# A change to a kernel

A Trainium2 kernel in Tile for eight cores. Each change is traced through the code before it is run; then its result is given, and at the end why.

## The inputs

From the reference program:

~~~python
kernel_name = 'mk_conv_preact_d1_conv_nchw128_79d41f'
_drawn_inputs = setup_float32
def setup_float32(seed: int = 0):
    np.random.seed(seed)
    _w = jnp.asarray
    def _rec_inputs():
        import jax
        import jax.numpy as jnp
        _gk = jax.random.key(0)
        x = -8.268e-05 + 0.9999 * jax.random.normal(jax.random.fold_in(_gk, 1), (8, 128, 224, 224), jnp.float32)
        return x
    x = _rec_inputs()
    def _L0_conv_setup():
        import jax, jax.numpy as jnp
        import numpy as np
        WS = 7
        NUM_HEADS = 4
        key = jax.random.key(0)
        k1, k2, k3 = jax.random.split(key, 3)
        B, C, H, W = (8, 128, 224, 224)
        x = jax.random.normal(k1, (B, C, H, W), dtype=jnp.float32)
        w_qkv = jax.random.normal(k2, (3 * C, C), dtype=jnp.float32) * C ** (-0.5)
        w_proj = jax.random.normal(k3, (C, C), dtype=jnp.float32) * C ** (-0.5)
        return {'x': x, 'w_qkv': w_qkv, 'w_proj': w_proj}
    _L0_conv_all = _L0_conv_setup()
    _L0_conv_in = {k: v for k, v in _L0_conv_all.items() if k in ('w_qkv', 'w_proj', )}
    del _L0_conv_all
    return {
        "x": x,
        "L0_conv_w_qkv": _L0_conv_in["w_qkv"],
        "L0_conv_w_proj": _L0_conv_in["w_proj"],
    }
def setup_float32(seed=0):
    import zlib
    import numpy as np
    out = dict(_drawn_inputs(seed))
    spreads = {}
    factors = {}
    for name, (base, spread) in spreads.items():
        noise = np.random.default_rng([zlib.crc32(name.encode()), seed]).standard_normal(out[name].shape)
        drawn = base * np.exp(spread * noise) if base else spread * noise
        out[name] = jnp.asarray(drawn.astype(out[name].dtype))
    for name, factor in factors.items():
        out[name] = (out[name] * factor).astype(out[name].dtype)
    return out
def setup_inputs():
    return {k: jnp.asarray(v).astype(jnp.bfloat16) for k, v in setup_float32(0).items()}
~~~

## The kernel

This version passes the check below.

~~~python
import concourse.tile as tile
from concourse import mybir
from concourse.libnrt import PhysicalAddress, logical_to_physical_core_id
from concourse.kernels.custom_comms.operand import get_peer_info
from concourse.masks import make_identity
BF = mybir.dt.bfloat16
F32 = mybir.dt.float32
AF = mybir.ActivationFunctionType
ALU = mybir.AluOpType
AX = mybir.AxisListType
ET = mybir.EngineType
N_CORES = 8
WS = 7
NT = WS * WS
HEADS = 4
SCALE = 32.0 ** -0.5
EPS = 1e-5
LIFT = 2.0 ** 20
SAFE = 1e17
ARMS = 256
NSTG = 3
NX = 7
LOOK = 4
def input_shard_spec():
    return {"x": (None, None, ("core_a", "core_b", "hbm"), None)}
def kernel(tc, ins, outs):
    nc = tc.nc
    out = outs[0]
    x = ins["x"]
    w_qkv = ins["L0_conv_w_qkv"]
    w_proj = ins["L0_conv_w_proj"]
    B, C, HL, W = x.shape
    RPI = HL // WS
    WPR = W // WS
    TOK = WS * W
    UT = TOK // 2
    QT = TOK // 4
    UPI = 2 * RPI
    NU = B * UPI
    groups = [list(range(N_CORES))]
    pid = nc.sync.partition_id()
    nc.scalar.preload_act_table_set("natural_log_exp_and_others")
    with (
        tc.sbuf_pool(name="const", bufs=1) as cp,
        tc.sbuf_pool(name="xs", bufs=NX) as xp,
        tc.sbuf_pool(name="stat", bufs=2) as stp,
        tc.sbuf_pool(name="w2", bufs=2) as w2,
        tc.sbuf_pool(name="w1", bufs=1) as w1,
        tc.sbuf_pool(name="w4", bufs=4) as w4,
        tc.psum_pool(name="pg", bufs=4) as psG,
    ):
        def load_x(b, after=None, pieces=1, t=None, which=None):
            if t is None:
                t = xp.tile([128, HL * W], BF, name="xs")
            xv = x[b].rearrange("c h w -> c (h w)")
            n = HL * W // pieces
            for i in range(pieces) if which is None else which:
                d = nc.sync.dma_start(out=t[:, i * n:(i + 1) * n], in_=xv[:, i * n:(i + 1) * n])
                if after is not None:
                    tc.add_manual_dep(d.ins, after.ins.name, mybir.DependencyInfo(mybir.DependencyClass.Sync, mybir.DependencyReason.DATA), reason="the statistics exchange goes first")
            return t
        strips = {0: load_x(0, pieces=4)}
        wraw = cp.tile([128, 4, 128], BF, name="wraw")
        nc.sync.dma_start(out=wraw[:, 0:3, :], in_=w_qkv[:, :].rearrange("(t o) c -> o t c", t=3))
        nc.sync.dma_start(out=wraw[:, 3, :], in_=w_proj[:, :])
        if B > 1:
            strips[1] = load_x(1, pieces=2, which=[0])
        ident = cp.tile([128, 128], BF, name="ident")
        make_identity(nc, ident[:])
        negid = cp.tile([128, 128], BF, name="negid")
        nc.gpsimd.tensor_scalar(out=negid[:], in0=ident[:], scalar1=-1.0, scalar2=None, op0=ALU.mult)
        gg = cp.tile([128, 128], F32, name="gg")
        nc.gpsimd.memset(gg[:], 1.0 / 32.0)
        gv = gg[:].rearrange("p (g c) -> p g c", c=4)
        nc.gpsimd.affine_select(out=gv, in_=gv, pattern=[[-4, 32], [0, 4]], compare_op=ALU.is_ge, fill=0.0, base=0, channel_multiplier=1)
        nc.gpsimd.affine_select(out=gv, in_=gv, pattern=[[4, 32], [0, 4]], compare_op=ALU.is_ge, fill=0.0, base=3, channel_multiplier=-1)
        ones = cp.tile([128, 1], F32, name="ones")
        nc.gpsimd.memset(ones[:], 1.0)
        epst = cp.tile([128, 1], F32, name="epst")
        nc.vector.memset(epst[:], EPS)
        wT = cp.tile([128, 4, 128], BF, name="wT")
        wps = psG.tile([128, 2, 512], F32, name="g")[:, 0, :]
        for i in range(4):
            nc.tensor.matmul(wps[:, i * 128:(i + 1) * 128], lhsT=wraw[:, i, :], rhs=ident[:], start=True, stop=True)
        nc.scalar.activation(wT[:, 0:3, :].rearrange("p a b -> p (a b)"), wps[:, 0:384], AF.Copy)
        nc.scalar.activation(wT[:, 3, :], wps[:, 384:512], AF.Copy, scale=1.0 / LIFT)
        xhs = [cp.tile([128, WPR // 2, 64], BF, name=f"xh{i}") for i in range(LOOK + 1)]
        kss = [cp.tile([128, UT + 16], BF, name=f"ks{i}") for i in range(2)]
        for padded in xhs:
            nc.gpsimd.memset(padded[:, :, NT:64], 0.0)
        for padded in kss:
            nc.gpsimd.memset(padded[:, UT:UT + 16], 0.0)
        stg = [cp.tile([128, N_CORES - 1, TOK], BF, name=f"stg{i}") for i in range(NSTG)]
        everys = [cp.tile([128, N_CORES, 2], F32, name=f"every{b}") for b in range(B)]
        allf = cp.tile([128, N_CORES, 2], F32, name="allf")
        affine = {}
        bsts = {}
        NBN = 14
        BW = HL * W // NBN
        def stats_part(b, i0, i1):
            if b >= B:
                return
            if b not in bsts:
                bst = stp.tile([128, NBN, 6], F32, name="bst")
                bsts[b] = bst
            for i in range(i0, i1):
                nc.vector.bn_stats(bsts[b][:, i, :], strips[b][:, i * BW:(i + 1) * BW])
        def moments(mv):
            s2 = stp.tile([128, 2], F32, name="s2")
            nc.vector.tensor_copy(s2[:, 0:1], mv[:, 0:1])
            nc.vector.scalar_tensor_tensor(out=s2[:, 1:2], in0=mv[:, 0:1], scalar=mv[:, 0:1], in1=mv[:, 1:2], op0=ALU.mult, op1=ALU.add)
            return s2
        def stats_first():
            t = strips[0]
            n = HL * W
            w = n // 16
            on_act = ((4, 8), (12, 13))
            on_dve = (0, 1, 2, 3, 8, 9, 10, 11, 13, 14, 15)
            share = len(on_dve) / 16
            bst = stp.tile([128, len(on_dve), 6], F32, name="bst0")
            for k, q in enumerate(on_dve):
                nc.vector.bn_stats(bst[:, k, :], t[:, q * w:(q + 1) * w])
            junk = w2.tile([128, HEADS, QT], BF, name="e")[:].rearrange("p h c -> p (h c)")
            acc = stp.tile([128, 2, 2], F32, name="acc0")
            for k, (lo, hi) in enumerate(on_act):
                m = (hi - lo) * w
                nc.scalar.activation(junk[:, 0:m], t[:, lo * w:hi * w], AF.Copy, scale=1.0 / n, accum_out=acc[:, k, 0:1])
                nc.scalar.activation(junk[:, 0:m], t[:, lo * w:hi * w], AF.Square, scale=n ** -0.5, accum_out=acc[:, k, 1:2])
            both = stp.tile([128, 2], F32, name="both")
            nc.vector.tensor_tensor(out=both[:], in0=acc[:, 0, :], in1=acc[:, 1, :], op=ALU.add)
            mv = stp.tile([128, 2], F32, name="mv")
            nc.vector.bn_aggr(mv[:], bst[:])
            s2 = moments(mv)
            nc.vector.scalar_tensor_tensor(out=s2[:], in0=s2[:], scalar=share, in1=both[:], op0=ALU.mult, op1=ALU.add)
            bsts[0] = s2
        def stats_moments(b):
            mv = stp.tile([128, 2], F32, name="mv")
            nc.vector.bn_aggr(mv[:], bsts[b][:])
            bsts[b] = moments(mv)
        def stats_send(b):
            every = everys[b]
            inc = cc.remote_dma_broadcast_einops(every[:], bsts[b][:], remote_sem=cc.sems[b], repeat="R p f -> S p R f")
            cc.wait_inc(cc.sems[b], inc, acquire=[every[:]])
            return cc.last_trigger
        def stats_groups(b, spare=None):
            if b >= B:
                return
            if spare is None:
                spare = psG.tile([128, 2, 512], F32, name="g")
            gp = spare[:, 1, 0:2 * N_CORES]
            nc.tensor.matmul(gp, lhsT=gg[:], rhs=everys[b][:].rearrange("p r f -> p (r f)"), start=True, stop=True)
            bsts[b] = gp
        def stats_sums(b):
            if b >= B:
                return
            tot = cp.tile([128, 2], F32, name=f"tot{b}")
            nc.vector.tensor_reduce(out=tot[:], in_=bsts[b].rearrange("p (r f) -> p f r", f=2), op=ALU.add, axis=AX.X)
            var = stp.tile([128, 1], F32, name="var")
            nc.vector.scalar_tensor_tensor(out=var[:], in0=tot[:, 0:1], scalar=tot[:, 0:1], in1=tot[:, 1:2], op0=ALU.mult, op1=ALU.subtract)
            nc.vector.tensor_scalar(out=var[:], in0=var[:], scalar1=0.0, scalar2=None, op0=ALU.min)
            bsts[b] = tot, var
        def stats_rstd(b):
            if b >= B:
                return
            tot, var = bsts[b]
            rstd = cp.tile([128, 1], F32, name=f"rstd{b}")
            lnv = stp.tile([128, 1], F32, name="lnv")
            nc.scalar.activation(lnv[:], var[:], AF.Ln, bias=epst[:], scale=-1.0)
            bsts[b] = tot, rstd, lnv
        def stats_exp(b):
            if b >= B:
                return
            tot, rstd, lnv = bsts[b]
            nc.scalar.activation(rstd[:], lnv[:], AF.Exp, scale=-0.5)
            affine[b] = tot, rstd
        def stats_bias(b):
            if b >= B:
                return
            tot, rstd = affine[b]
            bias = cp.tile([128, 1], F32, name=f"bias{b}")
            nc.vector.scalar_tensor_tensor(out=bias[:], in0=tot[:, 0:1], scalar=-1.0, in1=rstd[:], op0=ALU.mult, op1=ALU.mult)
            affine[b] = rstd, bias
        def stats_step(t):
            for m, i0, i1 in parts.get(t, ()):
                stats_part(m, i0, i1)
                if i1 == NBN:
                    stats_moments(m)
        def keep_warm(n):
            spare = psG.tile([128, 2, 512], F32, name="g")
            for _ in range(n):
                nc.tensor.matmul(spare[:, 0, :], lhsT=ident[:], rhs=strips[0][:, 0:512], start=True, stop=True)
        U = {}
        def where(t):
            b, q = divmod(t, UPI)
            r, u = divmod(q, 2)
            return b, r, u
        def unit_view(ap, r, u):
            return ap[:, r * TOK:(r + 1) * TOK].rearrange("p (i w j) -> p w i j", i=WS, j=WS)[:, u * (WPR // 2):(u + 1) * (WPR // 2), :, :]
        def norm(t, eng):
            if t >= NU:
                return
            b, r, u = where(t)
            rstd, bias = affine[b]
            xh = xhs[t % (LOOK + 1)]
            eng.tensor_scalar(out=xh[:, :, 0:NT].rearrange("p w (i j) -> p w i j", j=WS), in0=unit_view(strips[b], r, u), scalar1=rstd[:], scalar2=bias[:], op0=ALU.mult, op1=ALU.add)
            U[t] = {"xh": xh}
        def qk_tile(t, which):
            d = U[t]
            nm = ("qs", "ks")[which]
            tl = kss[t % 2] if which else w2.tile([128, UT], BF, name=nm)
            d[nm] = tl
            g = psG.tile([128, 2, 512], F32, name="g")
            for q in range(2):
                nc.tensor.matmul(g[:, q, 0:QT], lhsT=wT[:, which, :], rhs=d["xh"][:, 8 * q:8 * q + 8, 0:NT], start=True, stop=True)
            return tl[:, 0:UT].rearrange("p (a b) -> p a b", a=2), g[:, :, 0:QT]
        def v_tile(t):
            d = U[t]
            d["vt"] = w4.tile([128, 8, 128], BF, name="vt")
            g = psG.tile([128, 2, 512], F32, name="g")
            for q in range(2):
                for p in range(4):
                    w0 = (q * 4 + p) * 2
                    nc.tensor.matmul(g[:, q, p * 128:(p + 1) * 128], lhsT=d["xh"][:, w0:w0 + 2, :].rearrange("p w n -> p (w n)"), rhs=wT[:, 2, :], start=True, stop=True)
            return d["vt"][:].rearrange("p (q a) b -> p q (a b)", q=2), g[:]
        def ev_both(pair, split):
            o, i = (a.rearrange("p a b -> p (a b)") for a in pair)
            one = ev_act((o[:, 0:split], i[:, 0:split]))
            if split == 1024:
                return
            two = ev_dve((o[:, split:], i[:, split:]))
            tc.declare_no_dep(two.ins, one.ins, reason="the two halves of a tile")
        flags = cp.tile([128, 2, NU], F32, name="flags")
        def ev_act(pair):
            return nc.scalar.activation(pair[0], pair[1], AF.Copy)
        def ev_dve(pair):
            return nc.vector.tensor_copy(pair[0], pair[1])
        def scores(t, hp, exact=False):
            d = U[t]
            S = psG.tile([128, 2, 512], F32, name="g")
            for p in range(8):
                for j in range(2):
                    w0 = (p * 2 + j) * NT
                    for hh in range(2):
                        h = 2 * hp + hh
                        nc.tensor.matmul(S[64 * j:64 * j + 64, hh, p * NT:(p + 1) * NT], lhsT=d["ks"][32 * h:32 * h + 32, w0:w0 + 64], rhs=d["qs"][32 * h:32 * h + 32, w0:w0 + NT], start=(p == 0 or not exact), stop=not exact, skip_group_check=exact)
            d["S%d" % hp] = S
        def shift_by_max(t):
            d = U[t]
            m2 = w2.tile([128, 2, QT], BF, name="o")
            for hp in range(2):
                nc.vector.tensor_reduce(out=m2[:, hp, :], in_=d["S%d" % hp][:, :, 0:QT].rearrange("p h c -> p c h"), op=ALU.max, axis=AX.X)
            mx = w1.tile([128, QT], BF, name="rr")
            nc.vector.tensor_tensor(out=mx[:], in0=m2[:, 0, :], in1=m2[:, 1, :], op=ALU.max)
            for hp in range(2):
                for hh in range(2):
                    nc.tensor.matmul(d["S%d" % hp][:, hh, 0:QT], lhsT=negid[:], rhs=mx[:], start=False, stop=True, skip_group_check=True)
        def exp(t, hp):
            d = U[t]
            if hp == 0:
                d["e"] = w2.tile([128, HEADS, QT], BF, name="e")
            nc.scalar.activation(d["e"][:, 2 * hp:2 * hp + 2, :], d["S%d" % hp][:, :, 0:QT], AF.Exp, scale=SCALE)
        def dsum(t):
            d = U[t]
            D = psG.tile([128, 2, 512], F32, name="g")
            for h in range(HEADS):
                nc.tensor.matmul(D[:, 0, 0:QT], lhsT=ident[:], rhs=d["e"][:, h, :], start=(h == 0), stop=(h == HEADS - 1))
            d["D"] = D
        def recip(t, check=True):
            d = U[t]
            ld = w1.tile([128, QT], F32, name="ld")
            nc.scalar.activation(ld[:], d["D"][:, 0, 0:QT], AF.Ln, scale=1.0 / LIFT)
            rr = w1.tile([128, QT], BF, name="rr")
            nc.scalar.activation(rr[:], ld[:], AF.Exp, scale=-1.0, **(dict(accum_out=flags[:, 0, t:t + 1]) if check else {}))
            if check:
                junk = w1.tile([128, QT], BF, name="junk")
                nc.vector.tensor_scalar(out=junk[:], in0=rr[:], scalar1=1.0, scalar2=None, op0=ALU.mult, op1=ALU.min, accum_out=flags[:, 1, t:t + 1])
            d["rr"] = rr
            d["ld"] = ld
        def amul(t):
            d = U[t]
            a = w2.tile([128, HEADS, QT], BF, name="a")
            nc.vector.tensor_tensor(out=a[:], in0=d["e"][:], in1=d["rr"][:, None, :].to_broadcast([128, HEADS, QT]), op=ALU.mult)
            d["a"] = a
        def av(t):
            d = U[t]
            g = psG.tile([128, 2, 512], F32, name="g")
            for p in range(8):
                for h in range(HEADS):
                    for j in range(2):
                        nc.tensor.matmul(g[32 * h:32 * h + 32, j, p * NT:(p + 1) * NT], lhsT=d["vt"][64 * j:64 * j + NT, p, 32 * h:32 * h + 32], rhs=d["a"][64 * j:64 * j + NT, h, p * NT:(p + 1) * NT], start=True, stop=True, tile_position=(64 * j, 32 * h))
            d["av"] = g
        def oevac(t):
            d = U[t]
            o = w2.tile([128, 2, QT], BF, name="o")
            nc.scalar.activation(o[:], d["av"][:, :, 0:QT], AF.Copy)
            d["o"] = o
        def outp(t):
            b, r, u = where(t)
            d = U[t]
            g = psG.tile([128, 2, 512], F32, name="g")
            for j in range(2):
                nc.tensor.matmul(g[:, j, 0:QT], lhsT=wT[:, 3, :], rhs=d["o"][:, j, :], start=True, stop=True)
            d["pp"] = g
        def outadd(t):
            b, r, u = where(t)
            g = U[t]["pp"]
            for j in range(2):
                xv = unit_view(strips[b], r, u)[:, j::2, :, :]
                nc.vector.tensor_tensor(out=xv, in0=g[:, j, 0:QT].rearrange("p (w i j) -> p w i j", i=WS, j=WS), in1=xv, op=ALU.add)
        def peers(arm):
            rk = arm.logical % N_CORES
            base = arm.logical - rk
            return rk, [PhysicalAddress.from_phys(logical_to_physical_core_id(base + q, arm.node_id_4), node_id=arm.node_id_4) for q in range(N_CORES)]
        def mine_of(i):
            b, r = divmod(i, RPI)
            return strips[b][:, r * TOK:(r + 1) * TOK]
        halves = ((0, 3), (3, N_CORES - 1))
        token = cp.tile([1, 2, 2 * NSTG], F32, name="token")
        def store(i, gated=False):
            b, r = divmod(i, RPI)
            nc.sync.dma_start(out=out[b, :, r * WS:(r + 1) * WS, :].rearrange("c i w -> c (i w)"), in_=mine_of(i))
            for h, (lo, hi) in enumerate(halves):
                if gated:
                    k = 2 * (i % NSTG) + h
                    nc.sync.dma_start(out=token[:, 1, k:k + 1], in_=token[:, 0, k:k + 1])
                nc.sync.dma_start(
                    out=out[b].rearrange("c (k h) w -> c k (h w)", k=N_CORES)[:, 1 + lo:1 + hi, r * TOK:(r + 1) * TOK],
                    in_=stg[i % NSTG][:, lo:hi, :],
                )
        def ship(i):
            mine = mine_of(i)
            st = stg[i % NSTG]
            recv = cc.sems[B + 1 + i % NSTG]
            go = cc.sems[B + 1 + NSTG + i % NSTG]
            for arm in tc.SwitchCoreId([ET.Pool, ET.SP], n=ARMS):
                rk, at = peers(arm)
                me = arm.pa
                if rk == 0:
                    inc = sum(get_peer_info(at[q], me).peer_dma_mask.bit_count() for q in range(1, N_CORES))
                    gated = 0 < i <= B * RPI - NSTG
                    if gated:
                        release(i - 1, arm.pa, at, 2 * (i % NSTG))
                    cc.wait_inc(recv, inc, acquire=[st[:]])
                    store(i, gated)
                else:
                    if i >= NSTG:
                        cc.wait_inc(go, 1, acquire_for_writing=[], block_collective=True)
                    z = at[0]
                    cc.remote_dma(st[:, rk - 1, :], mine, remote_sem=recv, pid=z.pnc, routing_id=z.rid, dma_engine_mask=get_peer_info(me, z).peer_dma_mask)
        def release(i, me, at, k):
            st = stg[i % NSTG]
            go = cc.sems[B + 1 + NSTG + i % NSTG]
            done = cc.sems[B + 1 + 2 * NSTG]
            for h, (lo, hi) in enumerate(halves):
                for q in range(1 + lo, 1 + hi):
                    mask = get_peer_info(me, at[q]).peer_dma_mask
                    cc.remote_sem_update(go, pid=at[q].pnc, routing_id=at[q].rid, dma_engine_mask=mask & -mask, release=[st[:, lo:hi, :]], local_sem=done)
                nc.gpsimd.memset(token[:, 0, k + h:k + h + 1], 1.0)
        def settle():
            done = cc.sems[B + 1 + 2 * NSTG]
            for arm in tc.SwitchCoreId([ET.Pool], n=ARMS):
                if arm.logical % N_CORES == 0:
                    cc.wait_inc(done, (B * RPI - NSTG) * (N_CORES - 1), block_collective=True)
        def ship_alone(i):
            b, r = divmod(i, RPI)
            mine = mine_of(i)
            st = stg[i % NSTG]
            with tc.collective(replica_groups=groups, shared_outs=[st[:]], sems=1, alternate_barrier_sems=True) as cc:
                (recv,) = cc.sems
                for arm in tc.SwitchCoreId([ET.Pool], n=ARMS):
                    rk, at = peers(arm)
                    me = arm.pa
                    if rk == 0:
                        inc = sum(get_peer_info(at[q], me).peer_dma_mask.bit_count() for q in range(1, N_CORES))
                        cc.wait_entry_barrier(synchronizes=[st[:]])
                        cc.wait_inc(recv, inc, acquire=[st[:]])
                    else:
                        z = at[0]
                        cc.remote_dma(st[:, rk - 1, :], mine, remote_sem=recv, pid=z.pnc, routing_id=z.rid, dma_engine_mask=get_peer_info(me, z).peer_dma_mask)
            with tc.If(pid == 0):
                store(i)
        def flags_local():
            worst = stp.tile([128, 2], F32, name="worst")
            nc.vector.tensor_reduce(out=worst[:, 0:1], in_=flags[:, 0, :], op=ALU.max, axis=AX.X)
            nc.vector.tensor_reduce(out=worst[:, 1:2], in_=flags[:, 1, :], op=ALU.min, axis=AX.X)
            fine = stp.tile([128, 2], F32, name="fine")
            nc.vector.tensor_scalar(out=fine[:, 0:1], in0=worst[:, 0:1], scalar1=SAFE, scalar2=None, op0=ALU.is_le)
            nc.vector.tensor_scalar(out=fine[:, 1:2], in0=worst[:, 1:2], scalar1=1.0 / SAFE, scalar2=None, op0=ALU.is_ge)
            return fine
        def flags_send(fine):
            inc = cc.remote_dma_broadcast_einops(allf[:], fine[:], remote_sem=cc.sems[B], repeat="R p f -> S p R f")
            cc.wait_inc(cc.sems[B], inc, acquire=[allf[:]])
        def flags_count(allf):
            low = stp.tile([128, 1], F32, name="low")
            nc.vector.tensor_reduce(out=low[:], in_=allf[:].rearrange("p r f -> p (r f)"), op=ALU.min, axis=AX.X)
            cnt = psG.tile([128, 2, 512], F32, name="g")
            nc.tensor.matmul(cnt[0:1, 0, 0:1], lhsT=ones[:], rhs=low[:], start=True, stop=True)
            good = stp.tile([1, 1], mybir.dt.int32, name="good")
            nc.vector.tensor_copy(good[:], cnt[0:1, 0, 0:1])
            _, vals = nc.values_load_multi_w_load_instructions(good[0:1, 0:1], min_val=0, max_val=128, skip_runtime_bounds_check_because="a count of 128 partitions")
            return vals[0]
        parts = {}
        def plan(m, first, counts):
            i = 0
            for k, n in enumerate(counts):
                if n and m < B:
                    parts.setdefault(first + k, []).append((m, i, i + n))
                i += n
        plan(1, 0, (4, 4, 3))
        parts = {t: [(m, i0 + 3, i1 + 3) for m, i0, i1 in v] for t, v in parts.items()}
        for m in range(2, B):
            plan(m, 3 + 7 * (m - 2), (2,) * 7 if m > 2 else (3, 3, 2, 2, 2, 2))
        with tc.collective(replica_groups=groups, shared_outs=[t[:] for t in everys + stg + [allf]], sems=B + 2 + 2 * NSTG) as cc, tc.manual_schedule():
            stats_first()
            trig = stats_send(0)
            if B > 1:
                load_x(1, after=trig, pieces=2, t=strips[1], which=[1])
            for b in range(2, min(B, NX)):
                strips[b] = load_x(b, after=trig)
            keep_warm(6)
            stats_groups(0)
            stats_sums(0)
            stats_rstd(0)
            stats_exp(0)
            stats_bias(0)
            keep_warm(7)
            norm(0, nc.vector)
            for t in range(1, LOOK):
                norm(t, nc.gpsimd)
            ev_act(qk_tile(0, 0))
            ke = qk_tile(0, 1)
            one = ev_dve((ke[0][:, 0, :], ke[1][:, 0, :]))
            two = ev_act((ke[0][:, 1, :], ke[1][:, 1, :]))
            tc.declare_no_dep(two.ins, one.ins, reason="the two halves of a tile")
            keep_warm(2)
            scores(0, 0)
            scores(0, 1)
            stats_part(1, 0, 3)
            exp(0, 0)
            qe = qk_tile(1, 0)
            exp(0, 1)
            ev_act(qe)
            ev_dve(qk_tile(1, 1))
            vz = v_tile(0)
            dsum(0)
            ev_both(vz, 512)
            recip(0)
            ev_both(v_tile(1), 512)
            amul(0)
            for t in range(NU + 2):
                b, q8 = divmod(t, UPI)
                cur = t < NU
                pre = t + 2 < NU
                pv = 0 <= t - 1 < NU
                pp = 0 <= t - 2 < NU
                if q8 == 6 and cur and b > 0 and b + NX - 1 < B:
                    strips[b + NX - 1] = load_x(b + NX - 1)
                if cur and t > 0:
                    exp(t, 0)
                    exp(t, 1)
                if pv and t > 1:
                    amul(t - 1)
                if q8 == 4 and cur:
                    stats_bias(b + 1)
                if t == NU:
                    fine = flags_local()
                if pre:
                    ev_both(v_tile(t + 2), 1024 if t % 2 == 0 and t in parts else 512)
                    ev_act(qk_tile(t + 2, 0))
                if t > 2:
                    stats_step(t)
                if pp:
                    outp(t - 2)
                    outadd(t - 2)
                if pv:
                    av(t - 1)
                    oevac(t - 1)
                if cur and t > 0:
                    dsum(t)
                    if q8 == 3:
                        stats_groups(b + 1, U[t]["D"])
                        stats_sums(b + 1)
                if pre:
                    ev_dve(qk_tile(t + 2, 1))
                if t <= 2:
                    stats_step(t)
                if q8 == 3 and cur:
                    stats_rstd(b + 1)
                if cur and t > 0:
                    recip(t)
                if q8 == 3 and cur:
                    stats_exp(b + 1)
                if t + 1 < NU:
                    scores(t + 1, 0)
                    scores(t + 1, 1)
                for n in range(max(U) + 1, min(t + LOOK + 1, NU)):
                    if n // UPI in affine:
                        norm(n, nc.gpsimd)
                for m, i0, i1 in parts.get(t, ()):
                    if i1 == NBN:
                        stats_send(m)
                if t == NU:
                    flags_send(fine)
                if t >= 2 and (t - 2) % 2 == 1:
                    ship((t - 2) // 2)
            settle()
        good = flags_count(allf)
        with tc.If(good < 128):
            for t in range(NU):
                if t % UPI == 0:
                    strips[t // UPI] = load_x(t // UPI)
                norm(t, nc.vector)
                ev_act(qk_tile(t, 0))
                ev_dve(qk_tile(t, 1))
                ev_act(v_tile(t))
                for hp in range(2):
                    scores(t, hp, exact=True)
                shift_by_max(t)
                for hp in range(2):
                    exp(t, hp)
                dsum(t)
                recip(t, check=False)
                amul(t)
                av(t)
                oevac(t)
                outp(t)
                outadd(t)
                if t % 2 == 1:
                    ship_alone(t // 2)
~~~

## The check

Each version is built for the chip and then run in the instruction-level simulator with its race detector on. The run must end, and the outputs must be finite and agree with the reference within bounds. A version can fail by a data race, a semaphore race, a deadlock, NaN or inf, wrong values, a read of memory that it has not written, or a refusal by the build. The simulator fills memory that was never written with NaN and refuses most reads of bytes that still belong to an earlier tile. Tile gives a tile its slot at its first write; tiles of one tag take their slots in the order in which the code first writes them, while other ready work may be reordered; a deadlock over slots is found when the kernel is built.

## Change 1, to the kernel above

~~~diff
--- before.py
+++ after.py
@@ -16,7 +16,6 @@
 SCALE = 32.0 ** -0.5
 EPS = 1e-5
 LIFT = 2.0 ** 20
-SAFE = 1e17
 ARMS = 256
 NSTG = 3
 NX = 7
@@ -67,6 +66,8 @@
             strips[1] = load_x(1, pieces=2, which=[0])
         ident = cp.tile([128, 128], BF, name="ident")
         make_identity(nc, ident[:])
+        quarter = cp.tile([128, 128], BF, name="quarter")
+        nc.gpsimd.tensor_scalar(out=quarter[:], in0=ident[:], scalar1=0.25, scalar2=None, op0=ALU.mult)
         negid = cp.tile([128, 128], BF, name="negid")
         nc.gpsimd.tensor_scalar(out=negid[:], in0=ident[:], scalar1=-1.0, scalar2=None, op0=ALU.mult)
         gg = cp.tile([128, 128], F32, name="gg")
@@ -229,7 +230,7 @@
                 return
             two = ev_dve((o[:, split:], i[:, split:]))
             tc.declare_no_dep(two.ins, one.ins, reason="the two halves of a tile")
-        flags = cp.tile([128, 2, NU], F32, name="flags")
+        flags = cp.tile([128, NU], F32, name="flags")
         def ev_act(pair):
             return nc.scalar.activation(pair[0], pair[1], AF.Copy)
         def ev_dve(pair):
@@ -263,19 +264,15 @@
             d = U[t]
             D = psG.tile([128, 2, 512], F32, name="g")
             for h in range(HEADS):
-                nc.tensor.matmul(D[:, 0, 0:QT], lhsT=ident[:], rhs=d["e"][:, h, :], start=(h == 0), stop=(h == HEADS - 1))
+                nc.tensor.matmul(D[:, 0, 0:QT], lhsT=quarter[:], rhs=d["e"][:, h, :], start=(h == 0), stop=(h == HEADS - 1))
             d["D"] = D
-        def recip(t, check=True):
+        def recip(t):
             d = U[t]
             ld = w1.tile([128, QT], F32, name="ld")
-            nc.scalar.activation(ld[:], d["D"][:, 0, 0:QT], AF.Ln, scale=1.0 / LIFT)
-            rr = w1.tile([128, QT], BF, name="rr")
-            nc.scalar.activation(rr[:], ld[:], AF.Exp, scale=-1.0, **(dict(accum_out=flags[:, 0, t:t + 1]) if check else {}))
-            if check:
-                junk = w1.tile([128, QT], BF, name="junk")
-                nc.vector.tensor_scalar(out=junk[:], in0=rr[:], scalar1=1.0, scalar2=None, op0=ALU.mult, op1=ALU.min, accum_out=flags[:, 1, t:t + 1])
+            nc.scalar.activation(ld[:], d["D"][:, 0, 0:QT], AF.Ln, scale=4.0 / LIFT)
+            rr = w2.tile([128, QT], BF, name="rr")
+            nc.scalar.activation(rr[:], ld[:], AF.Exp, scale=-1.0)
             d["rr"] = rr
-            d["ld"] = ld
         def amul(t):
             d = U[t]
             a = w2.tile([128, HEADS, QT], BF, name="a")
@@ -289,10 +286,10 @@
                     for j in range(2):
                         nc.tensor.matmul(g[32 * h:32 * h + 32, j, p * NT:(p + 1) * NT], lhsT=d["vt"][64 * j:64 * j + NT, p, 32 * h:32 * h + 32], rhs=d["a"][64 * j:64 * j + NT, h, p * NT:(p + 1) * NT], start=True, stop=True, tile_position=(64 * j, 32 * h))
             d["av"] = g
-        def oevac(t):
+        def oevac(t, check=True):
             d = U[t]
             o = w2.tile([128, 2, QT], BF, name="o")
-            nc.scalar.activation(o[:], d["av"][:, :, 0:QT], AF.Copy)
+            nc.scalar.activation(o[:], d["av"][:, :, 0:QT], AF.Copy, **(dict(accum_out=flags[:, t:t + 1]) if check else {}))
             d["o"] = o
         def outp(t):
             b, r, u = where(t)
@@ -380,12 +377,10 @@
             with tc.If(pid == 0):
                 store(i)
         def flags_local():
-            worst = stp.tile([128, 2], F32, name="worst")
-            nc.vector.tensor_reduce(out=worst[:, 0:1], in_=flags[:, 0, :], op=ALU.max, axis=AX.X)
-            nc.vector.tensor_reduce(out=worst[:, 1:2], in_=flags[:, 1, :], op=ALU.min, axis=AX.X)
+            finite = stp.tile([128, NU], F32, name="finite")
+            nc.vector.tensor_scalar(out=finite[:], in0=flags[:], scalar1=0.0, scalar2=0.0, op0=ALU.mult, op1=ALU.is_equal)
             fine = stp.tile([128, 2], F32, name="fine")
-            nc.vector.tensor_scalar(out=fine[:, 0:1], in0=worst[:, 0:1], scalar1=SAFE, scalar2=None, op0=ALU.is_le)
-            nc.vector.tensor_scalar(out=fine[:, 1:2], in0=worst[:, 1:2], scalar1=1.0 / SAFE, scalar2=None, op0=ALU.is_ge)
+            nc.vector.tensor_reduce(out=fine[:], in_=finite[:].rearrange("p (a b) -> p a b", a=2), op=ALU.min, axis=AX.X)
             return fine
         def flags_send(fine):
             inc = cc.remote_dma_broadcast_einops(allf[:], fine[:], remote_sem=cc.sems[B], repeat="R p f -> S p R f")
@@ -409,7 +404,10 @@
         plan(1, 0, (4, 4, 3))
         parts = {t: [(m, i0 + 3, i1 + 3) for m, i0, i1 in v] for t, v in parts.items()}
         for m in range(2, B):
-            plan(m, 3 + 7 * (m - 2), (2,) * 7 if m > 2 else (3, 3, 2, 2, 2, 2))
+            if m == 2:
+                plan(m, 3, (3, 3, 2, 2, 2, 2))
+            else:
+                plan(m, 9 + 8 * (m - 3), (2, 2, 2, 2, 2, 2, 1, 1))
         with tc.collective(replica_groups=groups, shared_outs=[t[:] for t in everys + stg + [allf]], sems=B + 2 + 2 * NSTG) as cc, tc.manual_schedule():
             stats_first()
             trig = stats_send(0)
@@ -462,10 +460,8 @@
                     amul(t - 1)
                 if q8 == 4 and cur:
                     stats_bias(b + 1)
-                if t == NU:
-                    fine = flags_local()
                 if pre:
-                    ev_both(v_tile(t + 2), 1024 if t % 2 == 0 and t in parts else 512)
+                    ev_both(v_tile(t + 2), 512)
                     ev_act(qk_tile(t + 2, 0))
                 if t > 2:
                     stats_step(t)
@@ -500,7 +496,7 @@
                     if i1 == NBN:
                         stats_send(m)
                 if t == NU:
-                    flags_send(fine)
+                    flags_send(flags_local())
                 if t >= 2 and (t - 2) % 2 == 1:
                     ship((t - 2) // 2)
             settle()
@@ -519,10 +515,10 @@
                 for hp in range(2):
                     exp(t, hp)
                 dsum(t)
-                recip(t, check=False)
+                recip(t)
                 amul(t)
                 av(t)
-                oevac(t)
+                oevac(t, check=False)
                 outp(t)
                 outadd(t)
                 if t % 2 == 1:
~~~

### Trace

1. The hunks, in order.
 - `SAFE` is deleted.
 - `quarter`, [128,128] bf16 in `cp`, is made on GpSimd from `ident`.
 - `flags` goes from [128,2,NU] to [128,NU].
 - `dsum` takes `quarter` as lhsT.
 - `recip` loses `check`, `junk`, both accumulators and `d["ld"]`. Its Ln scale becomes `4.0 / LIFT`, and `rr` moves from `w1` to `w2`.
 - `oevac` gains `check` and `accum_out=flags[:, t:t + 1]`.
 - `flags_local` builds `finite` [128,NU] and reduces it to `fine` [128,2].
 - `plan` for m>=3 becomes `9 + 8 * (m - 3)` with eight steps.
 - `ev_both` of V always splits at 512, and `flags_local` moves to the end of trip t=NU.
 - The fallback calls follow the new signatures.

2. Sizes. HL=28, W=224, RPI=4, WPR=32, TOK=1568, UT=784, QT=392, UPI=8, B=8, NU=64. `flags[:, t:t+1]` covers t=0..63 and fits.

3. Removed names. Does anything still read `SAFE`, `junk`, `worst` or `d["ld"]`? `SAFE` stood only in `flags_local`, whose new body lacks it. `ld` is read only inside `recip` as a local. `recip(t, check=False)` is replaced in the fallback, and the other calls are `recip(0)` and `recip(t)`. Nothing dangles.

4. `quarter`. It is written after `make_identity(nc, ident[:])` by a one-input GpSimd op in SBUF, and each partition is read by the core that writes it. The GPSIMD warning of the Trainium skill concerns partitions another Q7 core wrote; Tile also tracks the dependency on `ident`. The first reader is `dsum(0)`, much later, under the same name. 0.25 is exact in bf16, so D = sum/4 exactly scaled, and `scale=4.0 / LIFT` gives Ln(sum/LIFT) as before. `start=(h == 0)` still opens the group. The value is unchanged.

5. `rr` in `w2`, two slots. `recip(0)` writes slot 0, and `amul(0)` reads it before the loop. At t=1 `recip(1)` takes slot 1. At t=2 `amul(1)` reads it, then `recip(2)` takes slot 0, whose last reader ran long before. At t=63 the same holds: `amul(62)` precedes `recip(63)`. Does `shift_by_max`, which still calls `w1.tile(... name="rr")`, collide? It is a different pool, with one slot released after the four `negid` matmuls, and in the fallback `recip` no longer shares it. No wait cycle arises.

6. Space. Large items per partition: xs 87808, stg 65856, xhs 10240, kss 3200; old `w2` 2*(1568+3136+3136+1568)=18816; `vt` 8192; old `w1` 3136; constants about 4.2 KB and statistics about 2.7 KB. That totals about 204.1 KB in decimal bytes. The growth is rr +1568, junk −784, quarter +256, flags −256, finite +512 and worst −64, so about +1.2 KB. The sum is about 205400 against about 208 KiB. Some 7 KB remain, so it fits.

7. The accumulator in `oevac`. `nc.scalar.activation(o[:], d["av"][:, :, 0:QT], AF.Copy, accum_out=flags[:, t:t+1])`. Is the operand fully written? `av` covers 32h..32h+32 for h=0..3, so 128 partitions; j=0,1 covers both banks; p=0..7 covers 8*49=392 columns. All read bytes are written. The accumulator output is fp32 in SBUF. Does the pattern of two free dims break a [128,1] accumulator? The Trainium skill's activation-table page says the accumulator adds fp32 results along the free dim, and that SBUF or PSUM operands and bf16 or fp32 work alike; it states no limit to one free dim. Copy with `accum_out` is already used in `stats_first`. Even if only part of the 784 elements entered the sum, the value would stay finite for these inputs. The builder's own rule for this shape is not visible, which leaves a small residue.

8. Are all 64 flags written before the read? Trip t calls `oevac(t - 1)` under `pv`, so t=1 writes column 0 and t=64 writes column 63 (`0 <= 63 < 64`). `flags_send(flags_local())` stands in trip 64 after that block. At the old position, ahead of `av(63)`, column 63 would have been missing; the move settles it. ACT writes and DVE reads through Tile's tracked dependency.

9. The test itself. `flags*0.0` gives 0 or −0 for finite values; `is_equal 0.0` on DVE's fp32 path gives 1. Does −0 fail? Equality as a float comparison holds; the Trainium skill's remark about −0.0 being truthy concerns logical ops, not comparisons. `finite` viewed as `p a b` with a=2 is [128,2,32]; min over X gives [128,2], which matches `fine[:]`. The tensor sent keeps its shape, so the broadcast and `allf` [128,8,2] match. `low`=1 per partition, so the count is 128 and `good < 128` is false: the fallback is skipped.

10. Is av finite here? Scores after SCALE are of order 1 to 10, e is well inside bf16, rr is about 2^20/sum, and sums of 784 values near 2^20 are far below fp32's maximum. Key rows 49..63 read the next window or the zeroed 16 columns of `kss` (735+64=799 <= 800), and `av` reads only 49 rows. No NaN arises.

11. The plan. m=2: t=3..8, counts 3,3,2,2,2,2 = 14. m=3: t=9..16, six twos and two ones = 14. m=4: 17..24; m=5: 25..32; m=6: 33..40; m=7: 41..48. No two images share a trip. At t=16 the part is (3,13,14), so `i1 == NBN` and `stats_moments(3)` runs, then `stats_send(3)` at the trip's end. `bst`, with two slots, is never held by more than one image at a time in the loop.

12. Is each exchange sent before its use? `stats_groups(b + 1, ...)` for m runs at t=8(m−1)+3: m=3 at 19 (sent 16), m=5 at 35 (sent 32), m=7 at 51 (sent 48). Each comes three trips later, the margin m=2 already has (sent 8, used 11). `stats_bias` at q8==4 still precedes the first norm of the next image, n=8b+8 at t=8b+4.

13. Are the strips present? m<=6 are loaded before the loop. m=7 loads at t=14 (b=1, q8=6) and is read from t=41. `outadd` first changes image m at t=8m+2, long after its statistics: t=58 against 48 for m=7.

14. Cross-core cycles. Sends now fall at even trips 16, 24, 32, 40, 48, while `ship` falls at odd trips. Could a peer stuck in `ship` hold back statistics core 0 needs? Before trip 16 the last ship is i=6 (t=15); its `go` comes from `release(3)` in core 0's `ship(4)` at t=11. Core 0 first needs image 3's data at t=19. In the middle, before trip 32, i=14 (t=31) needs `ship(12)` at t=27, and core 0 needs image 5 at t=35. Every wait points to an earlier trip, so no cycle forms. Semaphore indices and increment totals are untouched: `done` still expects 29*7.

15. `ev_both(..., 512)`. The halves are columns 0..511 and 512..1023, i.e. banks 0 and 1 of `g`, and disjoint parts of `vt`. ACT and DVE touch different banks, so `declare_no_dep` hides no collision.

16. Fallback. `oevac(t, check=False)` writes no flag, and `recip(t)` has no accumulator, so its signatures agree. It must still build, and it does as traced.

17. Weighing. No fault is certain or likely. The riskiest new access is the read of `flags[:, 63]`, closed by `flags_send(flags_local())` standing after `oevac(t - 1)` in trip 64. The remaining doubt is the builder's view of the two-dim accumulating activation. The forecast is a pass.

Verdict before the run: it passes the check (chance of passing: 90 in 100).

### Result

The version passed the check.

## Why change 1 passed

A near version read memory that it had not written, or went out of bounds:

~~~text
concourse.bass_interp.WorkerFailure: Worker process crashed during simulation: 1 (exit code 1), 2 (exit code 1), 3 (exit code 1), 4 (exit code 1), 5 (exit code 1), 6 (exit code 1), 7 (exit code 1), 8 (exit code 1)
Worker 1 raised RuntimeError: Attempt to read data for sbuf tensor flags_179 (id: 35) accessed memory that's partially uninitialized
(The other workers' errors are in this exception's `raised`, and on stderr.)
~~~

From that version to this one:

~~~diff
--- before.py
+++ after.py
@@ -461,6 +461,4 @@
                 if q8 == 4 and cur:
                     stats_bias(b + 1)
-                if t == NU:
-                    fine = flags_local()
                 if pre:
                     ev_both(v_tile(t + 2), 512)
@@ -499,5 +497,5 @@
                         stats_send(m)
                 if t == NU:
-                    flags_send(fine)
+                    flags_send(flags_local())
                 if t >= 2 and (t - 2) % 2 == 1:
                     ship((t - 2) // 2)
~~~

The place most easily broken is column 63 of `flags`. The change moves the writer: the kernel before it filled `flags` through `accum_out` in `recip(t)` and in the `junk` line, so column 63 was complete in trip 63, and `fine = flags_local()` early in trip NU = 64 was safe. Now `oevac(t - 1)` writes `flags[:, t - 1:t]`, so column 63 is written only in trip 64, after `av(63)`.

`flags_local` reads the whole tile with `in0=flags[:]`. The passing version calls it in `flags_send(flags_local())`, below `oevac(t - 1)` in that trip, so all 64 columns exist and Tile orders the Vector read after the ScalarE writes.

The near version kept `if t == NU: fine = flags_local()` above that call. Its run stopped with `flags_179` "partially uninitialized": 63 columns written, the last not. The message names the tensor, not the column; the code leaves only column 63. Tile orders accesses as traced, so a read written ahead of its producer stays ahead of it.

The deciding rule is the check's: a version can fail by a read of memory that it has not written, as here by the Vector read of `flags[:]`. The writing trip comes from the code. What the near version's stale column would give on a chip was not run.

The trace in hindsight. Step 8 decided it: `oevac(63)` runs in trip 64 and the read now follows it; the near version's message confirms its sentence on the old position. No step that the verdict rests on is false, but two are loose. Step 6 splits its small items wrongly: with each tile padded to 32 bytes, the statistics come to 1920 bytes over two slots, not about 2.7 KB, and the constants to 5056, not about 4.2 KB; the total hardly moves and the fit stands. Step 14's "Every wait points to an earlier trip" is too wide: core 0's `store(i)` waits for the peers' sends of `ship(i)` in the same trip, which closes no cycle because those sends wait on core 0's earlier trips only. The other recounts agree: 29*7 = 203 for `done`, space growth about 1.2 KB, sends at 16, 24, 32, 40, 48 against uses three trips later. Step 7 rested on an unseen builder rule for an accumulating ScalarE read with two free dims; the pass settles that the build and simulator accept it, nothing about the chip. Step 10's score range was an estimate; the pass shows finite results for these inputs. Step 4 relied on the unprinted body of `make_identity`.

To carry over. When a change moves the writer of a per-trip flag to a later pipeline stage, find the trip and the line that write the last column, and check that the reader of the whole tile is traced below them.
